# A change to a kernel

A Trainium2 kernel in raw Bass. Each change is traced through the code before it is run; then its result is given, and at the end why.

## The inputs

The reference program's inputs, by name, type and shape:

~~~text
L0_attn_x: float32 [16, 256, 128]
L0_attn_W: float32 [128, 384]
L0_attn_b: float32 [384]
L0_ffn_gamma_light: float32 [128]
L0_ffn_wq_light: float32 [128, 512]
L0_ffn_wkv_light: float32 [128, 1024]
L0_ffn_wo_light: float32 [512, 128]
L0_ffn_q_routing_token: float32 [128]
L0_ffn_kv_routing_token: float32 [128]
L0_ffn_gamma_heavy: float32 [128]
L0_ffn_wq_heavy: float32 [128, 512]
L0_ffn_wkv_heavy: float32 [1024, 128]
L0_ffn_wo_heavy: float32 [512, 128]
L0_c: float32 [16, 128]
L0_wmod: float32 [128, 768]
~~~

## The kernel

This version passes the check below. Parts that the changes do not touch are left out, as marked.

~~~python
from contextlib import ExitStack
import numpy as np
import concourse.bass as bass
from concourse import mybir
from concourse.alu_op_type import AluOpType as ALU
ACT = mybir.ActivationFunctionType
AX = mybir.AxisListType
F32 = mybir.dt.float32
F32R = mybir.dt.float32r
P = 128
B, N, D = 16, 256, 128
C = N // P
HEADS, DH = 8, 64
HID = HEADS * DH
# ... lines 15 to 21 left out
PAIRS = B // 2
def at_least(eng, sem, value):
    if isinstance(value, int) and value <= 0:
        return
    eng.wait_ge(sem, value)
def run_stages(eng, stages, units, first, last, extra=None):
    def step(p, k):
        for lag, f in stages:
            q, kk = p + (k - lag) // units, (k - lag) % units
            if isinstance(p, int) and not 0 <= q < PAIRS:
                continue
            f(q, kk)
        if extra is not None:
            extra(p, k)
    deepest = max(lag for lag, _ in stages)
    tail = -(-deepest // units)
    for p in range(first):
        for k in range(units):
            step(p, k)
    with eng.Fori(first, last) as p:
        for k in range(units):
            step(p, k)
    for p in range(last, PAIRS + tail):
        for k in range(units):
            step(p, k)
def adaln_routed_attention(nc, x, w_attn, b_attn, gamma_l, wq_l, wkv_l, wo_l, q_tok, kv_tok,
                           gamma_h, wq_h, wkv_h, wo_h, c, wmod, out):
    with ExitStack() as ctx:
# ... lines 50 to 53 left out
        ps = [ctx.enter_context(nc.psum_tensor(f"bank{i}", [P, 512], F32)) for i in range(8)]
# ... lines 55 to 81 left out
        VH_w = [sb(f"VH_w_{s}", [P, HID], F32R) for s in ("hi", "lo")]
# ... lines 83 to 85 left out
        R = 2 * B
# ... lines 87 to 101 left out
        selT = sb("selT", [P, 2, C, R])
# ... lines 103 to 161 left out
        xt = [[sb(f"xt{i}{s}", [P, N], F32R) for s in ("hi", "lo")] for i in two]
        xh = [sb(f"xh{i}", [P, C, D]) for i in two]
        U = [[sb(f"U{i}{s}", [P, HEADS, N], F32R) for s in ("hi", "lo")] for i in two]
        V = [sb(f"V{i}", [P, C, HID]) for i in two]
# ... lines 166 to 189 left out
        a = {n: sem("a_" + n) for n in (
            "xl", "hp", "hT", "qkp", "vp", "qkT", "v", "Sp", "sm", "nmx", "p", "PTp", "PT", "Op", "ri",
            "ao", "x1", "st", "mv", "ve", "rs", "nm", "hn", "hm", "h2", "ss", "ssc", "rn", "s4", "S", "xh",
            "xhd0", "xhd1", "xp", "xhi", "xlo")}
        r = {n: sem("r_" + n) for n in (
            "Sd", "Sp", "rows", "smax", "m", "t", "e", "ln", "na", "tf", "sc", "top", "left", "w1", "w", "selp",
            "selT", "cum", "pp", "pos")}
        lt = {n: sem("l_" + n) for n in (
            "xt0", "xt1", "up", "vp", "hi", "lo", "v", "Sp", "mx", "p", "ri", "pn", "PTp", "PT", "Op", "oT", "outp", "fin", "x")}
        hv = {n: sem("h_" + n) for n in (
            "xt0", "xt1", "G", "xqp", "xq", "gtp", "gt", "tp", "thi", "tlo", "vp", "v", "Sp", "mx", "p", "ri", "pn",
            "PTp", "PT", "Op", "oT", "outp", "rt", "scp", "fin", "ob", "out0", "out1")}
        block = ctx.enter_context(nc.Block())
        CD_FIRST = 8 * (PAIRS - 1) - CD_ITERS
        TOP_FIRST = CD_FIRST + CD_ITERS + 2
        def b_par(k):
            return k // 4
# ... lines 207 to 213 left out
        def _(sp):
# ... lines 215 to 228 left out
            with sp.Fori(0, PAIRS) as p:
# ... lines 230 to 234 left out
            def load_light(p, k):
                b = 2 * p + k
                at_least(sp, lt["Sp"], 4 * (b - 1))
                sp.dma_start(xt[k][0][:, :].bitcast(F32), XT_hi[:, b, :].bitcast(F32)).then_inc(lt[f"xt{k}"], 16)
                sp.dma_start(xt[k][1][:, :].bitcast(F32), XT_lo[:, b, :].bitcast(F32)).then_inc(lt[f"xt{k}"], 16)
            for k in range(2):
                load_light(0, k)
            with sp.Fori(1, PAIRS) as p:
# ... lines 243 to 245 left out
            for k in range(2):
                sp.wait_ge(a[f"xhd{k}"], 16 * PAIRS)
            def load_heavy(p, k):
                b = 2 * p + k
                at_least(sp, hv["vp"], 2 * (b - 1))
                at_least(sp, hv["xqp"], b - 1)
                sp.dma_start(xt[k][0][:, :].bitcast(F32), XT_hi[:, b, :].bitcast(F32)).then_inc(hv[f"xt{k}"], 16)
                sp.dma_start(xt[k][1][:, :].bitcast(F32), XT_lo[:, b, :].bitcast(F32)).then_inc(hv[f"xt{k}"], 16)
                sp.dma_start(xh[k][:, :, :].rearrange("p c d -> p (c d)"), xh_dram[b]).then_inc(hv[f"xt{k}"], 16)
# ... lines 255 to 261 left out
            with sp.Fori(2, PAIRS) as p:
# ... lines 263 to 265 left out
            for p in range(PAIRS - 2, PAIRS):
                for k in range(2):
                    store(p, k)
            for k in range(2):
                sp.wait_ge(hv[f"out{k}"], 16 * PAIRS)
        @block.gpsimd
        def _(pool):
# ... lines 273 to 288 left out
                               fill=MASKED, base=0, channel_multiplier=1).then_inc(g_tab, 1)
            pool.memset(log_k[0:B, :], float(np.log(np.float32(K_Q)))).then_inc(g_tab, 1)
            for n, (lo, hi) in enumerate(((0, 4 * C), (4 * C, B * C))):
                pool.wait_ge(ve1_done, n + 1)
                pool.tensor_tensor(rs1[:, lo:hi], ve1[:, lo:hi], neg_half[:, lo:hi], ALU.pow).then_inc(rs1_done, 1)
            def residual(p, k):
                b = 2 * p + k
                pool.wait_ge(a["ao"], 2 * b + 2)
                pool.tensor_tensor(X[:, b], X[:, b], ao[k][:, :, :], ALU.add).then_inc(a["x1"], 1)
            def ln2_rstd(p, k):
                pool.wait_ge(a["ve"], 2 * p + k + 1)
                at_least(pool, a["hn"], 2 * (2 * p + k - 1))
                pool.tensor_tensor(rs2[k][:, :], ve2[k][:, :], neg_half[:, 0:C], ALU.pow).then_inc(a["rs"], 1)
            def modulate(p, k):
                b = 2 * p + k
                pool.wait_ge(a["hn"], 2 * b + 2)
                if isinstance(b, int) and b == 0:
                    pool.wait_ge(mod_in, 16)
                pool.tensor_tensor(hm[k][:, :, :], hn[k][:, :, :],
                                   mod_bc[:, b, 1:2, :].broadcast_to([P, C, D]), ALU.mult).then_inc(a["hm"], 1)
                pool.wait_ge(a["hm"], b + 1)
                at_least(pool, a["ss"], 2 * (b - 1))
                at_least(pool, a["xh"], 2 * (b - 1))
                pool.tensor_tensor(h2[k][:, :, :], hm[k][:, :, :],
                                   mod_bc[:, b, 2:3, :].broadcast_to([P, C, D]), ALU.add).then_inc(a["h2"], 1)
            def rms(p, k):
                pool.wait_ge(a["ssc"], 2 * p + k + 1)
                at_least(pool, a["xh"], 2 * (2 * p + k - 1))
                pool.tensor_tensor(rn[k][:, :], ssc[k][:, :], neg_half[:, 0:C], ALU.pow).then_inc(a["rn"], 1)
            run_stages(pool, [(4, residual), (5, modulate), (4, ln2_rstd), (6, rms)], 2, 5, PAIRS)
            pool.wait_ge(a["xlo"], B)
            def normalise(p, k):
                g = 8 * p + k
                pool.wait_ge(lt["ri"], g + 1)
                q = pr[k % 4][:, :].rearrange("p (h t) -> p h t", h=4)
                pool.tensor_tensor(q, q, rinv[k % 4][:, :, None].broadcast_to([P, 4, P]), ALU.mult)\
                    .then_inc(lt["pn"], 1)
            def add_light(p, k):
                if k % 2 == 0:
                    return
                b, w = 2 * p + k // 4, k % 4 // 2
                pool.wait_ge(lt["fin"], 2 * b + w + 1)
                pool.tensor_tensor(X[:, b, w, :], X[:, b, w, :], tmp[w][:, 0, :], ALU.add).then_inc(lt["x"], 1)
            run_stages(pool, [(5, normalise), (9, add_light)], 8, 3, PAIRS)
            def normalise_h(p, k):
                g = 8 * p + k
                pool.wait_ge(hv["ri"], g + 1)
                q = pr[k % 4][:, :].rearrange("p (h t) -> p h t", h=2)
                pool.tensor_tensor(q, q, rinv[k % 4][:, 0:2, None].broadcast_to([P, 2, N]), ALU.mult)\
                    .then_inc(hv["pn"], 1)
            def add_heavy(p, k):
                if k % 4 != 3:
                    return
                b = 2 * p + k // 4
                pool.wait_ge(hv["fin"], 2 * b + 2)
# ... lines 344 to 350 stand in the diff
            act.dma_start(c_sb[:, :], c).then_inc(c_in, 16)
            act.dma_start(wmod_sb[:, :], wmod).then_inc(wmod_in, 16)
            act.dma_start(w_at[:, :], w_attn).then_inc(w_at_in, 16)
            act.dma_start(gam_col[:, 0:1], gamma_l.rearrange("(p a) -> p a", a=1)).then_inc(col_in, 16)
            act.dma_start(gam_col[:, 1:2], gamma_h.rearrange("(p a) -> p a", a=1)).then_inc(col_in, 16)
            act.dma_start(wq_raw[:, 0, :], wq_l).then_inc(wl_in, 16)
            act.dma_start(wkv_raw[:, :], wkv_l).then_inc(wl_in, 16)
            act.dma_start(wq_raw[:, 1, :], wq_h).then_inc(wh_in, 16)
            kv_rows = wkv_h.rearrange("(q i t m) d -> i t m q d", i=2, t=2, m=DH)
            for i in range(2):
                act.dma_start(wk_hT[i * DH:(i + 1) * DH, :, :], kv_rows[i, 0]).then_inc(wh_in, 16)
                act.dma_start(wv_hT[i * DH:(i + 1) * DH, :, :], kv_rows[i, 1]).then_inc(wh_in, 16)
            act.dma_start(wo_l_sb[:, :, :], wo_l.rearrange("(q p) d -> p q d", p=P)).then_inc(wo_in, 16)
            act.dma_start(wo_h_sb[:, :, :], wo_h.rearrange("(q p) d -> p q d", p=P)).then_inc(wo_in, 16)
            act.wait_ge(c_in, 16)
            act.activation(c_e[:, :], c_sb[:, :], ACT.Exp, scale=-1.0).then_inc(c_exp, 1)
            act.wait_ge(w_small, 2)
            act.wait_ge(col_sb, 2)
            rs1_bc = rs1[:, :].rearrange("p (b c) -> p b c", c=C)
            nm1_bc = nm1[:, :].rearrange("p (b c) -> p b c", c=C)
            def ln1(p, k):
                b = 2 * p + k
                if isinstance(b, int):
                    act.wait_ge(nm1_done, 1 if b < 4 else 2)
                at_least(act, a["hp"], b - 1)
                for i in range(C):
                    act.activation(xl[k][:, i, :], X[:, b, i, :], ACT.Identity, bias=nm1_bc[:, b, i:i + 1],
                                   scale=rs1_bc[:, b, i:i + 1]).then_inc(a["xl"], 1)
            def h_evac(p, k):
                b = 2 * p + k
                act.wait_ge(a["hp"], b + 1)
                at_least(act, a["vp"], b - 1)
                act.activation(hT[k][:, :], ps[0][:, 0:N], ACT.Identity, bias=modT[:, 0, bass.ds(b, 1)],
                               scale=modT[:, 1, bass.ds(b, 1)]).then_inc(a["hT"], 1)
            def ln2(p, k):
                b = 2 * p + k
                act.wait_ge(a["nm"], b + 1)
                at_least(act, a["hm"], b - 1)
                for i in range(C):
                    act.activation(hn[k][:, i, :], X[:, b, i, :], ACT.Identity, bias=nm2[k][:, i:i + 1],
                                   scale=rs2[k][:, i:i + 1]).then_inc(a["hn"], 1)
            def w_evac(p, k):
                n = 2 * p + k - 1
                if isinstance(n, int) and n in TRANSPOSED:
                    act.wait_ge(w_ps, n + 1)
                    dst = (wqT[:, 0], wkT[:, :, :], wqT[:, 1])[TRANSPOSED.index(n)]
                    act.activation(dst, ps[7][:, :].rearrange("p (q d) -> p q d", q=4), ACT.Copy).then_inc(w_tr, 1)
            def qk_evac(p, k):
                b = 2 * p + k
                act.wait_ge(a["qkp"], b + 1)
                at_least(act, a["Sp"], b - 1)
                act.activation(qT[k][:, :], ps[2][:, 0:N], ACT.Identity, bias=bq_sc[:, :], scale=ATTN_SCALE)\
                    .then_inc(a["qkT"], 1)
                act.activation(kT[k][:, :], ps[2][:, N:2 * N], ACT.Identity, bias=b_col[:, 1:2]).then_inc(a["qkT"], 1)
            def exps_a(p, k):
# ... lines 406 to 413 left out
            def pt_evac_a(p, k):
                b = 2 * p + k
                act.wait_ge(a["PTp"], b + 1)
                at_least(act, a["Op"], b - 1)
# ... lines 418 to 430 left out
            run_stages(act, [(2, qk_evac), (1, h_evac), (6, squares), (3, exps_a), (5, ln2), (0, ln1), (3, pt_evac_a),
                             (7, xt_hi)], 2, 5, PAIRS, extra=w_evac)
# ... lines 433 to 439 left out
            def u_hi(p, k):
                b, j = 2 * p + k // 4, k % 4
                act.wait_ge(lt["up"], 4 * b + j + 1)
                act.activation(U[b_par(k)][0][:, 2 * j:2 * j + 2, :], ps[j == 1][:, :].rearrange("p (h t) -> p h t", h=2),
                               ACT.Copy).then_inc(lt["hi"], 1)
            def v_evac_l(p, k):
# ... lines 446 to 448 left out
                act.wait_ge(lt["vp"], 2 * b + w + 1)
                at_least(act, lt["Op"], 4 * (b - 2) + 2 * (w + 1))
                act.activation(V[b_par(k)][:, w, :], ps[1][:, :], ACT.Copy).then_inc(lt["v"], 1)
            def o_evac(p, k):
                g, b, j = 8 * p + k, 2 * p + k // 4, k % 4
                w, half = j // 2, j % 2
                act.wait_ge(lt["Op"], g + 1)
                at_least(act, lt["outp"], 2 * b + w - 1)
                act.activation(oT[w][:, 2 * half:2 * half + 2, :],
                               ps[6][:, 0:2 * P].rearrange("p (q t) -> p q t", q=2), ACT.Copy).then_inc(lt["oT"], 1)
            def exps(p, k):
                g = 8 * p + k
                act.wait_ge(lt["mx"], g + 1)
                at_least(act, lt["PTp"], g - 3)
                for i in range(4):
                    act.activation(pr[k % 4][:, i * P:(i + 1) * P], ps[2 + k % 2][:, i * P:(i + 1) * P], ACT.Exp,
                                   bias=nmx[k % 4][:, i:i + 1],
                                   accum_out=sums[k % 4][:, i:i + 1]).then_inc(lt["p"], 1)
            def cd_act(p, k):
                u = 8 * p + k
                if not isinstance(p, int) or CD_FIRST <= u < CD_FIRST + CD_ITERS:
                    cd_sums(u - CD_FIRST)
                elif u == CD_FIRST + CD_ITERS + 1:
                    act.wait_ge(r["tf"], 1)
                    act.activation(score[:, :], cd_t[:, :], ACT.Exp).then_inc(r["sc"], 1)
            run_stages(act, [(7, o_evac), (1, v_evac_l), (0, u_hi), (0, cd_act), (3, exps)], 8, 3, PAIRS - 1)
            def xq_evac(p, k):
                if k % 4:
                    return
                b = 2 * p + k // 4
                act.wait_ge(hv["xqp"], b + 1)
                act.activation(xq[b_par(k)][:, :], ps[7][:, 0:NQ], ACT.Copy).then_inc(hv["xq"], 1)
            def gt_evac(p, k):
                if k % 4:
                    return
                b = 2 * p + k // 4
                act.wait_ge(hv["gtp"], b + 1)
                act.activation(GT[b_par(k)][:, :, :], ps[7][:, P:3 * P].rearrange("p (c t) -> p c t", c=C),
                               ACT.Copy).then_inc(hv["gt"], 1)
            def t_hi(p, k):
                g, j = 8 * p + k, k % 4
                act.wait_ge(hv["tp"], g + 1)
                act.activation(U[b_par(k)][0][:, 2 * j:2 * j + 2, 0:NQ],
                               ps[0][:, 0:2 * NQ].rearrange("p (h t) -> p h t", h=2), ACT.Copy).then_inc(hv["thi"], 1)
            def exps_h(p, k):
                g = 8 * p + k
                act.wait_ge(hv["mx"], g + 1)
                at_least(act, hv["PTp"], g - 3)
                for i in range(2):
                    act.activation(pr[k % 4][:, i * N:(i + 1) * N], ps[2 + k % 2][:, i * N:(i + 1) * N], ACT.Exp,
                                   bias=nmx[k % 4][:, i:i + 1],
                                   accum_out=sums[k % 4][:, i:i + 1]).then_inc(hv["p"], 1)
            def rt_evac(p, k):
                if k % 4 != 3:
                    return
                b = 2 * p + k // 4
                act.wait_ge(hv["outp"], b + 1)
                act.activation(rt[b_par(k)][:, :], ps[7][:, 0:D], ACT.Copy).then_inc(hv["rt"], 1)
            def pt_evac_h(p, k):
                g = 8 * p + k
                act.wait_ge(hv["PTp"], g + 1)
                at_least(act, hv["Op"], g - 1)
# ... lines 511 to 517 stand in the diff
            def triple(out, weights, moving, start=True, stop=True):
                pe.matmul(out, weights[1], moving[0], start=start, stop=False)
                pe.matmul(out, weights[0], moving[1], start=False, stop=False)
                return pe.matmul(out, weights[0], moving[0], start=False, stop=stop)
            pe.wait_ge(g_tab, 1)
            pe.wait_ge(c_act, 1)
            pe.transpose(ps[4][:, 0:B], c_s[:, :], ident[0:B, 0:B]).then_inc(cT_ps, 1)
            pe.wait_ge(cT_sb, 1)
            pe.wait_ge(wmod_in, 16)
            for j in range(2):
                mm = pe.matmul(ps[7][:, j * B:(j + 1) * B], wmod_sb[:, j * D:(j + 1) * D], cT[:, :],
                               start=True, stop=True)
            mm.then_inc(col_ps, 1)
            pe.matmul(ps[5][0:B, :], cT[:, :], wmod_sb[:, 2 * D:6 * D], start=True, stop=True).then_inc(row_ps, 1)
            pe.wait_ge(w_at_in, 16)
            def w_piece(p, k):
                n = 2 * p + k
                if not isinstance(n, int) or n >= len(W_PIECES):
                    return
                if n == 0:
                    pe.wait_ge(col_sb, 2)
                    pe.wait_ge(wl_in, 32)
                else:
                    pe.wait_ge(*evacuated(n - 1))
                if n == 4:
                    pe.wait_ge(wh_in, 80)
                what, light = W_PIECES[n].split()[0], "light" in W_PIECES[n]
                for q in range(4):
                    o = ps[7][:, q * P:(q + 1) * P]
                    if what == "wv":
                        mm = pe.transpose(o, wv_hT[:, q, :], ident[:, :])
                    elif what in ("wq", "wk"):
                        src = wkv_raw[:, 0:HID] if what == "wk" else wq_raw[:, 0 if light else 1, :]
                        mm = pe.transpose(o, src[:, q * P:(q + 1) * P], ident[:, :])
                    else:
                        r0 = DH * (what == "odd")
                        if light:
                            mm = pe.matmul(o, wkT[r0:r0 + DH, q, :], wqT[r0:r0 + DH, 0, q, :], start=True, stop=True)
                        else:
                            mm = pe.matmul(o, wqT[r0:r0 + DH, 1, q, :], wk_hT[r0:r0 + DH, q, :], start=True, stop=True)
                mm.then_inc(w_ps, 1)
            def h_transpose(p, k):
                b = 2 * p + k
                pe.wait_ge(a["xl"], 2 * b + 2)
                at_least(pe, a["hT"], b)
                for i in range(C):
                    mm = pe.transpose(ps[0][:, i * P:(i + 1) * P], xl[k][:, i, :], ident[:, :])
                mm.then_inc(a["hp"], 1)
            def query_key(p, k):
                b = 2 * p + k
                pe.wait_ge(a["hT"], b + 1)
                at_least(pe, a["qkT"], 2 * b)
                pe.matmul(ps[2][:, 0:N], w_at[:, 0:D], hT[k][:, :], start=True, stop=True)
                pe.matmul(ps[2][:, N:2 * N], w_at[:, D:2 * D], hT[k][:, :], start=True, stop=True).then_inc(a["qkp"], 1)
            def value_a(p, k):
# ... lines 573 to 577 left out
                mm.then_inc(a["vp"], 1)
# ... lines 579 to 591 left out
            def values_a(p, k):
# ... lines 593 to 598 left out
                pe.matmul(ps[6][:, P:2 * P], pta[k][:, 2 * P:3 * P], va[k][:, 1, :], start=False, stop=True)\
                    .then_inc(a["Op"], 1)
# ... lines 601 to 607 left out
            run_stages(pe, [(0, h_transpose), (2, value_a), (3, values_a), (1, scores_a), (0, query_key), (6, x_transpose),
                            (2, p_transpose_a)], 2, 5, PAIRS, extra=w_piece)
# ... lines 610 to 618 left out
            def project(p, k):
# ... lines 620 to 624 left out
                for i in range(2):
                    mm = triple(ps[j == 1][:, i * N:(i + 1) * N], [u[:, 2 * j + i, :] for u in U_w],
                                (XT_hi[:, b, :], XT_lo[:, b, :]))
                mm.then_inc(lt["up"], 1)
            def project_v(p, k):
                b, w, par = 2 * p + k // 4, k % 4 - 2, b_par(k)
# ... lines 631 to 636 left out
                pe.wait_ge(lt[f"xt{par}"], 32 * (p + 1))
                triple(ps[1][:, :], [t[:, w * P:(w + 1) * P] for t in xt[par]],
                       [v[:, :] for v in V_w]).then_inc(lt["vp"], 1)
            def scores(p, k):
                g, b, j, par = 8 * p + k, 2 * p + k // 4, k % 4, b_par(k)
# ... lines 642 to 644 left out
                triple(ps[2 + k % 2][:, :].rearrange("p (h t) -> p h t", h=4),
                       [t[:, w * P:(w + 1) * P] for t in xt[par]],
                       [u[:, 4 * half:4 * half + 4, w * P:(w + 1) * P] for u in U[par]]).then_inc(lt["Sp"], 1)
# ... lines 648 to 654 left out
            def values(p, k):
                g, b, j, par = 8 * p + k, 2 * p + k // 4, k % 4, b_par(k)
# ... lines 657 to 660 left out
                for q in range(2):
                    for i in range(2):
                        h = 4 * half + 2 * q + i
                        mm = pe.matmul(ps[6][i * DH:(i + 1) * DH, q * P:(q + 1) * P],
                                       V[par][:, w, h * DH:(h + 1) * DH],
                                       pt[k % 2][:, (2 * q + i) * P:(2 * q + i + 1) * P], start=True, stop=True)
                mm.then_inc(lt["Op"], 1)
            def out_light(p, k):
                if k % 2 == 0:
                    return
                g, b, w = 8 * p + k, 2 * p + k // 4, k % 4 // 2
                pe.wait_ge(lt["oT"], g + 1)
                at_least(pe, lt["fin"], 2 * b + w)
                for q in range(4):
                    mm = pe.matmul(ps[7][:, 0:D], oT[w][:, q, :], wo_l_sb[:, q, :], start=(q == 0), stop=(q == 3))
                mm.then_inc(lt["outp"], 1)
            run_stages(pe, [(3, scores), (0, project), (8, out_light), (5, p_transpose), (6, values), (0, project_v)],
                       8, 3, PAIRS - 1)
            pe.wait_ge(r["w"], 2)
            pe.wait_ge(lt["fin"], 2 * B)
            for n in range(2):
                for i in range(C):
                    mm = pe.transpose(ps[7][:, (n * C + i) * R:(n * C + i + 1) * R], wsel[:, n, i * P:(i + 1) * P],
                                      ident[0:R, 0:R])
            mm.then_inc(r["selp"], 1)
            pe.wait_ge(r["selT"], 1)
            pe.matmul(ps[7][:, 0:B], tri[:, :], selT[:, 1, 0, 0:B], start=True, stop=True)
            pe.matmul(ps[7][:, B:2 * B], tri[:, :], selT[:, 1, 1, 0:B], start=True, stop=False)
            pe.matmul(ps[7][:, B:2 * B], ones[:, :], selT[:, 1, 0, 0:B], start=False, stop=True).then_inc(r["cum"], 1)
            pe.wait_ge(r["pp"], 1)
            pe.wait_ge(lt["lo"], 4 * B)
            pe.wait_ge(lt["v"], 2 * B)
            pe.wait_ge(lt["p"], 32 * PAIRS)
            pe.wait_ge(lt["PT"], 8 * PAIRS)
            pe.wait_ge(lt["oT"], 8 * PAIRS)
            def gather(p, k):
                if k % 4:
                    return
                b, par = 2 * p + k // 4, b_par(k)
                pe.wait_ge(hv["G"], 2 * b + 2)
                pe.wait_ge(hv[f"xt{par}"], 48 * (p + 1))
                at_least(pe, hv["gt"], b - 1)
                for i in range(C):
                    mm = pe.matmul(ps[7][:, 0:NQ], xh[par][:, i, :], G[par][:, i, :], start=(i == 0), stop=(i == C - 1))
                mm.then_inc(hv["xqp"], 1)
            def g_transpose(p, k):
                if k % 4:
                    return
                b, par = 2 * p + k // 4, b_par(k)
                at_least(pe, hv["fin"], 2 * (b - 1))
                for i in range(C):
                    mm = pe.transpose(ps[7][:, P + i * P:P + (i + 1) * P], G[par][:, i, :], ident[:, :])
                mm.then_inc(hv["gtp"], 1)
            def project_h(p, k):
                g, b, j, par = 8 * p + k, 2 * p + k // 4, k % 4, b_par(k)
                pe.wait_ge(hv["xq"], b + 1)
                at_least(pe, hv["tlo"], g)
                for i in range(2):
# ... lines 719 to 729 stand in the diff
                at_least(pe, hv["p"], 2 * (g - 1))
                for i in range(2):
                    mm = triple(ps[2 + k % 2][:, i * N:(i + 1) * N], [u[:, 2 * j + i, 0:NQ] for u in U[par]],
                                (XT_hi[:, b, :], XT_lo[:, b, :]))
                mm.then_inc(hv["Sp"], 1)
            def p_transpose_h(p, k):
                g = 8 * p + k
                pe.wait_ge(hv["pn"], g + 1)
                at_least(pe, hv["PT"], g - 1)
                for i in range(4):
                    mm = pe.transpose(ps[4 + k % 2][:, i * P:(i + 1) * P], pr[k % 4][:, i * P:(i + 1) * P], ident[:, :])
                mm.then_inc(hv["PTp"], 1)
            def values_h(p, k):
                g, b, j, par = 8 * p + k, 2 * p + k // 4, k % 4, b_par(k)
                pe.wait_ge(hv["PT"], g + 1)
                pe.wait_ge(hv["v"], 2 * b + 2)
                at_least(pe, hv["oT"], g)
                for w in range(C):
                    for i in range(2):
                        h = 2 * j + i
                        mm = pe.matmul(ps[6][i * DH:(i + 1) * DH, 0:NQ], V[par][:, w, h * DH:(h + 1) * DH],
                                       pt[k % 2][:, (2 * i + w) * P:(2 * i + w + 1) * P],
                                       start=(w == 0), stop=(w == C - 1))
                mm.then_inc(hv["Op"], 1)
            def out_heavy(p, k):
                if k % 4 != 3:
                    return
                g, b, par = 8 * p + k, 2 * p + k // 4, b_par(k)
                pe.wait_ge(hv["oT"], g + 1)
# ... lines 759 to 764 stand in the diff
            def scatter(p, k):
                if k % 4 != 3:
                    return
                b, par = 2 * p + k // 4, b_par(k)
                pe.wait_ge(hv["rt"], b + 1)
                for i in range(C):
# ... lines 771 to 778 stand in the diff
                (me, ce), (mo, co) = (st[..., 1], st[..., 2]), (st[..., 4], st[..., 5])
                dve.tensor_tensor(t[0], me, mo, ALU.add).then_inc(three, 1)
                dve.tensor_tensor(t[1], me, mo, ALU.subtract).then_inc(three, 1)
                dve.tensor_tensor(t[2], ce, co, ALU.add).then_inc(three, 1)
                dve.wait_ge(three, 3 * base + 3)
                dve.tensor_scalar(mean, t[0], 0.5, None, ALU.mult).then_inc(six, 1)
                dve.scalar_tensor_tensor(t[3], t[1], 0.25, t[1], ALU.mult, ALU.mult).then_inc(six, 1)
                dve.tensor_scalar(t[4], t[2], 1.0 / D, LN_EPS, ALU.mult, ALU.add).then_inc(six, 1)
                dve.wait_ge(six, 3 * base + 3)
                dve.tensor_tensor(ve, t[3], t[4], ALU.add).then_inc(seven, 1)
            def stats1(i):
                dve.wait_ge(x_in[i], 16)
                for b in range(4 * i, 4 * i + 4):
                    for q in range(C):
                        dve.bn_stats(st1[:, b, q, :], X[:, b, q, :]).then_inc(st1_done, 1)
            def mean_var1(n, lo, hi):
                dve.wait_ge(st1_done, C * hi)
                mean_var(st1[:, lo:hi, :, :].rearrange("p b c s -> p (b c) s"), [t1[:, i, C * lo:C * hi] for i in range(5)],
                         mean1[:, C * lo:C * hi], ve1[:, C * lo:C * hi], mv1_sums, mv1_parts, ve1_done, n)
            def neg_mean_rstd(n, lo, hi):
                dve.wait_ge(rs1_done, n + 1)
                dve.scalar_tensor_tensor(nm1[:, C * lo:C * hi], mean1[:, C * lo:C * hi], -1.0, rs1[:, C * lo:C * hi],
                                         ALU.mult, ALU.mult).then_inc(nm1_done, 1)
            dve.wait_ge(c_exp, 1)
            dve.tensor_scalar(c_d[:, :], c_e[:, :], 1.0, None, ALU.add).then_inc(c_den, 1)
            dve.wait_ge(c_den, 1)
            dve.reciprocal(c_r[:, :], c_d[:, :]).then_inc(c_den, 1)
            dve.wait_ge(c_den, 2)
            dve.wait_ge(c_in, 16)
            dve.tensor_tensor(c_s[:, :], c_sb[:, :], c_r[:, :], ALU.mult).then_inc(c_act, 1)
            stats1(0)
            mean_var1(0, 0, 4)
            dve.wait_ge(cT_ps, 1)
            dve.tensor_copy(cT[:, :], ps[4][:, 0:B]).then_inc(cT_sb, 1)
            dve.wait_ge(col_in, 64)
            dve.tensor_scalar(gam_sc[:, :], gam_col[:, :], HEAD_SCALE, None, ALU.mult).then_inc(w_small, 1)
            dve.tensor_scalar(bq_sc[:, :], b_col[:, 0:1], ATTN_SCALE, None, ALU.mult).then_inc(w_small, 1)
            stats1(1)
            neg_mean_rstd(0, 0, 4)
            dve.wait_ge(col_ps, 1)
            dve.tensor_copy(modT[:, 0, :], ps[7][:, 0:B]).then_inc(col_sb, 1)
            dve.tensor_scalar(modT[:, 1, :], ps[7][:, B:2 * B], 1.0, None, ALU.add).then_inc(col_sb, 1)
            dve.wait_ge(row_ps, 1)
            dve.tensor_copy(mod_raw[:, :, :], ps[5][0:B, :].rearrange("b (j d) -> b j d", j=4)).then_inc(row_sb, 1)
            stats1(2)
            dve.wait_ge(row_sb, 1)
            gates = mod_raw[:, 0:4:3, :]
            dve.tensor_scalar(gate_s[:, :, :], gates, 0.0, 2.0, ALU.is_ge, ALU.mult).then_inc(gate_done, 1)
            dve.scalar_tensor_tensor(gate_a[:, :, :], gates, -1.0, gates, ALU.mult, ALU.max).then_inc(gate_done, 1)
            dve.tensor_copy(mod_fix[:, 2, :], mod_raw[:, 1, :]).then_inc(fix_done, 1)
            dve.tensor_scalar(mod_fix[:, 1, :], mod_raw[:, 2, :], 1.0, None, ALU.add).then_inc(fix_done, 1)
            dve.wait_ge(gate_done, 2)
            dve.tensor_scalar(gate_m[:, :, :], gate_a[:, :, :], 0.25, None, ALU.max).then_inc(gate_done, 1)
            dve.wait_ge(gate_done, 3)
            dve.scalar_tensor_tensor(mod_fix[:, 0:4:3, :], gate_s[:, :, :], -1.0, gate_m[:, :, :], ALU.add, ALU.mult)\
# ... lines 834 to 837 left out
            dve.tensor_scalar(v_big[:, 0, :], wkv_raw[:, HID:2 * HID], gam_col[:, 0:1], None, ALU.mult).then_inc(v_scaled, 1)
# ... lines 839 to 847 left out
            def w_prods(p, k):
# ... lines 849 to 857 left out
                elif n == 8:
                    dve.wait_ge(w_prod, 5)
                    dve.tensor_copy(VH_w[0][:, :], v_big[:, 1, :]).then_inc(w_hi, 1)
                    dve.wait_ge(w_hi, 3)
                    dve.tensor_tensor(VH_w[1][:, :], v_big[:, 1, :], VH_w[0][:, :].bitcast(F32), ALU.subtract)\
                        .then_inc(w_split, 1)
                elif n not in TRANSPOSED:
                    dve.wait_ge(w_ps, n + 1)
                    if n == 7:
                        dve.tensor_scalar(v_big[:, 1, :], ps[7][:, :], gam_col[:, 1:2], None, ALU.mult).then_inc(w_prod, 1)
                    else:
                        dst, j = (big, 0) if n < 4 else (T_w, 1)
                        i = int("odd" in W_PIECES[n])
                        dve.scalar_tensor_tensor(dst[:, i:HEADS:2, :], ps[7][:, :].rearrange("p (h d) -> p h d", h=4),
                                                 gam_sc[:, j:j + 1], gam_bc[:, j:j + 1, :].broadcast_to([P, 4, D]),
                                                 ALU.mult, ALU.mult).then_inc(w_prod, 1)
            def v_evac(p, k):
                b = 2 * p + k
                dve.wait_ge(a["vp"], b + 1)
                at_least(dve, a["Op"], b - 1)
# ... lines 878 to 891 left out
            def neg_max_a(p, k):
# ... lines 893 to 895 left out
                dve.tensor_scalar(nmxa[k][:, :], mxa[k][:, :], -1.0, None, ALU.mult).then_inc(a["nmx"], 1)
            def attn_out(p, k):
                b = 2 * p + k
                dve.wait_ge(a["ri"], b + 1)
                dve.wait_ge(a["Op"], b + 1)
# ... lines 901 to 903 left out
                for i in range(C):
                    dve.scalar_tensor_tensor(ao[k][:, i, :], ps[6][:, i * P:(i + 1) * P], rinva[k][:, i:i + 1],
                                             mod_bc[:, b, 0, :], ALU.mult, ALU.mult).then_inc(a["ao"], 1)
# ... lines 907 to 919 left out
            def neg_mean_rstd2(p, k):
# ... lines 921 to 923 left out
                dve.scalar_tensor_tensor(nm2[k][:, :], mv2[k][:, :, 0], -1.0, rs2[k][:, :], ALU.mult, ALU.mult)\
                    .then_inc(a["nm"], 1)
            def route(p, k):
                b = 2 * p + k
                dve.wait_ge(a["h2"], b + 1)
                for i in range(C):
                    for t in range(2):
                        dve.tensor_tensor_reduce(rprod[:, k, 2 * i + t, :], h2[k][:, i, :], tok_bc[:, t, :], 1.0, 0.0,
                                                 ALU.mult, ALU.add, s4[k][:, 2 * i + t:2 * i + t + 1])\
# ... lines 933 to 939 left out
                dve.tensor_copy(S_all[:, b, :, :], s4[k][:, :].rearrange("p (c t) -> p c t", c=C)).then_inc(a["S"], 1)
            def xhat(p, k):
# ... lines 942 to 945 left out
                for i in range(C):
                    dve.tensor_scalar(xhs[k][:, i, :], h2[k][:, i, :], rn[k][:, i:i + 1], float(D) ** 0.5,
                                      ALU.mult, ALU.mult).then_inc(a["xh"], 1)
# ... lines 949 to 953 left out
            run_stages(dve, [(2, scores_ready), (4, stats_ready), (3, recip), (2, mask_max), (4, aggregate), (4, var_eps),
                             (2, neg_max_a), (5, route), (3, attn_out), (4, neg_mean_rstd2), (5, keep_scores), (6, xhat),
                             (7, xt_lo), (2, v_evac), (3, ln2_stats)], 2, 5, PAIRS, extra=w_prods)
# ... lines 957 to 975 left out
            def u_lo(p, k):
                b, j, par = 2 * p + k // 4, k % 4, b_par(k)
                dve.wait_ge(lt["hi"], 4 * b + j + 1)
                dve.tensor_tensor(U[par][1][:, 2 * j:2 * j + 2, :], ps[j == 1][:, :].rearrange("p (h t) -> p h t", h=2),
                                  U[par][0][:, 2 * j:2 * j + 2, :].bitcast(F32), ALU.subtract).then_inc(lt["lo"], 1)
# ... lines 981 to 989 left out
            def pt_evac(p, k):
                g = 8 * p + k
                dve.wait_ge(lt["PTp"], g + 1)
                at_least(dve, lt["Op"], g - 1)
                dve.tensor_copy(pt[k % 2][:, :], ps[4 + k % 2][:, :]).then_inc(lt["PT"], 1)
            def finish_light(p, k):
                if k % 2 == 0:
                    return
                b, w = 2 * p + k // 4, k % 4 // 2
                dve.wait_ge(lt["outp"], 2 * b + w + 1)
                at_least(dve, lt["x"], 2 * b + w - 1)
                dve.tensor_tensor(tmp[w][:, 0, :], ps[7][:, 0:D], mod_bc[:, b, 3, :], ALU.mult).then_inc(lt["fin"], 1)
            def top_round(n):
                src = score if n == 0 else left[(n + 1) % 2]
                if n:
                    dve.wait_ge(r["left"], n)
                dve.max(top8[n % 2][:, :], src[:, :]).then_inc(r["top"], 1)
                dve.wait_ge(r["top"], n + 1)
                dve.match_replace(left[n % 2][:, :], top8[n % 2][:, :], src[:, :], -1.0).then_inc(r["left"], 1)
            def cd_dve(p, k):
                u = 8 * p + k
                if not isinstance(p, int) or CD_FIRST < u < CD_FIRST + CD_ITERS:
                    cd_next(u - CD_FIRST)
                elif u == CD_FIRST + CD_ITERS:
                    dve.wait_ge(r["ln"], CD_ITERS)
                    dve.tensor_scalar(cd_na[:, :], cd_ln[:, :], cd_m[:, :], log_k[:, :], ALU.add, ALU.subtract)\
                        .then_inc(r["na"], 1)
                    dve.wait_ge(r["na"], CD_ITERS)
                    dve.tensor_scalar(cd_t[:, :], s_rows[:, :], cd_na[:, :], 0.0, ALU.subtract, ALU.min).then_inc(r["tf"], 1)
                elif TOP_FIRST <= u < 8 * PAIRS:
                    if u == TOP_FIRST:
                        dve.wait_ge(r["sc"], 1)
                    for n in range(3 * (u - TOP_FIRST), min(3 * (u - TOP_FIRST + 1), NQ // 8)):
                        top_round(n)
                elif u == 8 * PAIRS:
                    dve.tensor_scalar(w1m[:, :], score[:, :], -1.0, 1.0, ALU.mult, ALU.add).then_inc(r["w1"], 1)
                    dve.wait_ge(r["w1"], 1)
                    dve.tensor_tensor(wsel[:, 0, :], score[:, :], w1m[:, :], ALU.add).then_inc(r["w"], 1)
                    dve.wait_ge(r["left"], NQ // 8)
                    dve.tensor_scalar(wsel[:, 1, :], left[(NQ // 8 - 1) % 2][:, :], -1.0, None, ALU.is_equal)\
                        .then_inc(r["w"], 1)
            run_stages(dve, [(5, recip), (9, finish_light), (1, u_lo), (6, pt_evac), (3, neg_max)], 8, 3, PAIRS - 1,
                       extra=cd_dve)
            dve.wait_ge(r["selp"], 1)
            dve.tensor_copy(selT[:, :, :, :].rearrange("p n c r -> p (n c r)"), ps[7][:, 0:2 * C * R]).then_inc(r["selT"], 1)
            dve.wait_ge(r["cum"], 1)
            dve.wait_ge(r["selT"], 1)
            dve.tensor_tensor(pos_p[:, :, :], ps[7][:, 0:C * B].rearrange("p (c b) -> p c b", c=C),
                              selT[:, 1, :, 0:B], ALU.mult).then_inc(r["pp"], 1)
            dve.wait_ge(r["pp"], 1)
            dve.tensor_scalar(pos[:, :, :], pos_p[:, :, :], -1.0, None, ALU.add).then_inc(r["pos"], 1)
            dve.wait_ge(r["pos"], 1)
            def one_hot(p, k):
                if k % 4:
                    return
                b, par = 2 * p + k // 4, b_par(k)
                at_least(dve, hv["gtp"], b - 1)
                for i in range(C):
                    dve.tensor_scalar(G[par][:, i, :], iota[:, :], pos[:, i, bass.ds(b, 1)], None, ALU.is_equal)\
                        .then_inc(hv["G"], 1)
            def t_lo(p, k):
                g, b, j, par = 8 * p + k, 2 * p + k // 4, k % 4, b_par(k)
                dve.wait_ge(hv["thi"], g + 1)
# ... lines 1053 to 1064 stand in the diff
                dve.tensor_reduce(nmx[k % 4][:, 0:2], ps[2 + k % 2][:, :].rearrange("p (h t) -> p h t", h=2), AX.X,
                                  ALU.max, negate=True).then_inc(hv["mx"], 1)
            def recip_h(p, k):
                g = 8 * p + k
                dve.wait_ge(hv["p"], 2 * g + 2)
                dve.reciprocal(rinv[k % 4][:, 0:2], sums[k % 4][:, 0:2]).then_inc(hv["ri"], 1)
            def o_evac_h(p, k):
                g, b, j, par = 8 * p + k, 2 * p + k // 4, k % 4, b_par(k)
                dve.wait_ge(hv["Op"], g + 1)
                at_least(dve, hv["outp"], b - 1)
                dve.tensor_copy(oT[par][:, j, :], ps[6][:, 0:NQ]).then_inc(hv["oT"], 1)
            def finish_heavy(p, k):
                if k % 4 != 3:
                    return
                b, par = 2 * p + k // 4, b_par(k)
                dve.wait_ge(hv["scp"], b + 1)
                at_least(dve, hv["ob"], b - 1)
                for i in range(C):
                    dve.scalar_tensor_tensor(tmp[par][:, i, :], ps[7][:, P + i * P:P + (i + 1) * P],
# ... lines 1084 to 1091 stand in the diff
def kernel(**inputs):
    import numpy as _np
    import concourse.bacc as _bacc
    from concourse import mybir as _mybir
    from concourse.bass_utils import run_bass_kernel_spmd as _run
    nc = _bacc.Bacc("TRN2", target_bir_lowering=False, num_devices=1)
    arrays, args = {}, []
    for name in _INS:
        arr = _np.ascontiguousarray(inputs[name])
        arrays[f"in_{name}"] = arr
        args.append(nc.dram_tensor(f"in_{name}", arr.shape, _mybir.dt.from_np(arr.dtype), kind="ExternalInput").ap())
    out = nc.dram_tensor("out", (B, N, D), F32, kind="ExternalOutput").ap()
    adaln_routed_attention(nc, *args, out)
    r = _run(nc, [arrays], core_ids=[0])
    return r.results[0]["out"]
~~~

## The check

Each version is built for the chip and then run in the instruction-level simulator with its race detector on. The run must end, and the outputs must be finite and agree with the reference within bounds. A version can fail by a data race, a semaphore race, a deadlock, NaN or inf, wrong values, a read of memory that it has not written, or a refusal by the build. The simulator fills memory that was never written with NaN and refuses most reads of bytes that still belong to an earlier tile.

## Change 1, to the kernel above

~~~diff
--- before.py
+++ after.py
@@ -344,7 +344,7 @@
                 at_least(pool, hv[f"out{b_par(k)}"], 16 * p)
                 pool.tensor_tensor(ob[b_par(k)][:, :, :], X[:, b], tmp[b_par(k)][:, :, :], ALU.add)\
                     .then_inc(hv["ob"], 1)
-            run_stages(pool, [(6, normalise_h), (11, add_heavy)], 8, 3, PAIRS)
+            run_stages(pool, [(3, normalise_h), (11, add_heavy)], 8, 3, PAIRS)
         @block.scalar
         def _(act):
             act.preload_act_table_set("natural_log_exp_and_others")
@@ -511,7 +511,7 @@
                 act.activation(pt[k % 2][:, :], ps[4 + k % 2][:, :], ACT.Copy).then_inc(hv["PT"], 1)
             act.wait_ge(lt["Op"], 8 * PAIRS)
             act.wait_ge(lt["PT"], 8 * PAIRS)
-            run_stages(act, [(8, pt_evac_h), (5, exps_h), (2, t_hi), (10, rt_evac), (7, gt_evac), (0, xq_evac)],
+            run_stages(act, [(0, xq_evac), (10, rt_evac), (5, pt_evac_h), (0, t_hi), (7, gt_evac), (2, exps_h)],
                        8, 3, PAIRS)
         @block.tensor
         def _(pe):
@@ -719,11 +719,13 @@
                     mm = pe.matmul(ps[0][:, i * NQ:(i + 1) * NQ], T_w[:, 2 * j + i, :], xq[par][:, :],
                                    start=True, stop=True)
                 mm.then_inc(hv["tp"], 1)
-                if j % 2:
-                    w = j // 2
-                    at_least(pe, hv["v"], 2 * b + w)
-                    triple(ps[1][:, :], [t[:, w * P:(w + 1) * P] for t in xt[par]],
-                           [v[:, :] for v in VH_w]).then_inc(hv["vp"], 1)
+            def project_vh(p, k):
+                b, w, par = 2 * p + k // 4, k % 4 // 2, b_par(k)
+                if k % 2 == 0:
+                    return
+                at_least(pe, hv["v"], 2 * b + w)
+                triple(ps[1][:, :], [t[:, w * P:(w + 1) * P] for t in xt[par]],
+                       [v[:, :] for v in VH_w]).then_inc(hv["vp"], 1)
             def scores_h(p, k):
                 g, b, j, par = 8 * p + k, 2 * p + k // 4, k % 4, b_par(k)
                 pe.wait_ge(hv["tlo"], g + 1)
@@ -759,6 +761,7 @@
                 pe.wait_ge(hv["xq"], min(b + 4, B) if isinstance(b, int) else b + 4)
                 if isinstance(b, int) and b + 4 > B:
                     pe.wait_ge(hv["gt"], min(b + 2, B))
+                    pe.wait_ge(hv["fin"], 2 * b)
                 for q in range(4):
                     mm = pe.matmul(ps[7][:, 0:D], oT[par][:, q, :], wo_h_sb[:, q, :], start=(q == 0), stop=(q == 3))
                 mm.then_inc(hv["outp"], 1)
@@ -771,8 +774,8 @@
                     mm = pe.matmul(ps[7][:, P + i * P:P + (i + 1) * P], GT[par][:, i, :], rt[par][:, :],
                                    start=True, stop=True)
                 mm.then_inc(hv["scp"], 1)
-            run_stages(pe, [(4, scores_h), (2, project_h), (8, values_h), (10, out_heavy), (11, scatter),
-                            (7, g_transpose), (7, p_transpose_h), (0, gather)], 8, 3, PAIRS)
+            run_stages(pe, [(6, values_h), (0, gather), (0, project_vh), (7, g_transpose), (4, p_transpose_h),
+                            (0, project_h), (9, out_heavy), (10, scatter), (1, scores_h)], 8, 3, PAIRS)
         @block.vector
         def _(dve):
             def mean_var(st, t, mean, ve, three, six, seven, base=0):
@@ -1053,12 +1056,14 @@
                 dve.tensor_tensor(U[par][1][:, 2 * j:2 * j + 2, 0:NQ],
                                   ps[0][:, 0:2 * NQ].rearrange("p (h t) -> p h t", h=2),
                                   U[par][0][:, 2 * j:2 * j + 2, 0:NQ].bitcast(F32), ALU.subtract).then_inc(hv["tlo"], 1)
-                if j % 2:
-                    w = j // 2
-                    dve.wait_ge(hv["vp"], 2 * b + w + 1)
-                    at_least(dve, hv["Op"], 4 * (b - 1))
-                    dve.tensor_scalar(V[par][:, w, :], ps[1][:, :], selT[:, 0, w, bass.ds(B + b, 1)], None, ALU.mult)\
-                        .then_inc(hv["v"], 1)
+            def v_evac_h(p, k):
+                b, w, par = 2 * p + k // 4, k % 4 // 2, b_par(k)
+                if k % 2 == 0:
+                    return
+                dve.wait_ge(hv["vp"], 2 * b + w + 1)
+                at_least(dve, hv["Op"], 4 * (b - 1))
+                dve.tensor_scalar(V[par][:, w, :], ps[1][:, :], selT[:, 0, w, bass.ds(B + b, 1)], None, ALU.mult)\
+                    .then_inc(hv["v"], 1)
             def neg_max_h(p, k):
                 g = 8 * p + k
                 dve.wait_ge(hv["Sp"], g + 1)
@@ -1084,8 +1089,8 @@
                                              selT[:, 0, i, bass.ds(b, 1)], mod_bc[:, b, 3, :], ALU.mult, ALU.mult)\
                         .then_inc(hv["fin"], 1)
             dve.wait_ge(lt["x"], 2 * B)
-            run_stages(dve, [(0, one_hot), (3, t_lo), (6, recip_h), (4, neg_max_h), (8, o_evac_h), (11, finish_heavy)],
-                       8, 3, PAIRS)
+            run_stages(dve, [(7, o_evac_h), (12, finish_heavy), (1, v_evac_h), (0, one_hot), (1, t_lo), (2, neg_max_h),
+                             (3, recip_h)], 8, 3, PAIRS)
 _INS = ["L0_attn_x", "L0_attn_W", "L0_attn_b", "L0_ffn_gamma_light", "L0_ffn_wq_light", "L0_ffn_wkv_light",
         "L0_ffn_wo_light", "L0_ffn_q_routing_token", "L0_ffn_kv_routing_token", "L0_ffn_gamma_heavy",
         "L0_ffn_wq_heavy", "L0_ffn_wkv_heavy", "L0_ffn_wo_heavy", "L0_c", "L0_wmod"]
~~~

### Trace

1. The hunks, in order.
 - Pool: `normalise_h` lag 6→3 (`pr`, `rinv`, `ri`, `pn`).
 - Activation: lags become xq 0, rt 10, pt 5, t_hi 0, gt 7, exps 2, in a new order (banks 0, 2 to 5, 7).
 - PE: the V product leaves `project_h` and becomes `project_vh` (`xt`, bank 1, `v`, `vp`).
 - `out_heavy` gains `pe.wait_ge(hv["fin"], 2 * b)` in the tail.
 - PE list: values 6, gather 0, vh 0, g_transpose 7, p_transpose 4, project 0, out 9, scatter 10, scores 1.
 - DVE: `v_evac_h` is split from `t_lo` (`V`, `selT`, bank 1).
 - DVE list: o_evac 7, finish 12, v_evac 1, one_hot 0, t_lo 1, neg_max 2, recip 3.

2. Loop bounds. With s = 8p+k, the deepest lag is 12, so tail = 2 and s runs to 79. `finish_heavy(15)` has g=63 and falls at s=75. In the Fori, p starts at 3 and the deepest q is 3+(0-12)//8 = 1, so no negative index arises. PE in the Fori at p=7 reaches `out_heavy` with b=12 at k=4, and `b + 4` = 16 is reachable. b=13 falls at s=64, an integer p, and takes the tail branch. Bounds hold.

3. Split functions: are index and guard the same? The old code ran at odd j with w=j//2. The new one returns on even k and uses w=k%4//2: k=1,3,5,7 give w=0,1,0,1. `vp` still counts 2 per b. The xt wait sits in `gather(b)` (`48 * (p + 1)`) at s=4b, and `project_vh` first runs at s=4b+1. The reload waits `vp` ≥ 2(b-1) and `xqp` ≥ b-1, covering the readers of batch b-2. `t_lo` still defines its own names.

4. Bank 1 and V. `project_vh` (b,w) waits `v` ≥ 2b+w, so the previous evacuation is complete; `v_evac_h` waits `vp` ≥ 2b+w+1. V[par] overwrites batch b-2 after `Op` ≥ 4(b-1), all of its values. `values_h` waits `v` ≥ 2b+2. For b=0 and 1 there is no Op wait, but the `vp` matmul is issued after the light values on PE, and the Trainium skill (TensorE page) states that matmuls complete in program order. Ordered.

5. Bank 7, shared by PE, Activation and DVE. A same-bank overlap would be an error by the Trainium skill (PSUM page), disjoint columns included, so every pair matters. PE order by m: s=4m `gather(m)`, then `out_heavy(m-3)`; s=4m+1 `scatter(m-3)`; s=4m+3 `g_transpose(m-1)`.
 - gather(m) waits `gt` ≥ m-1: transpose m-2 has been evacuated.
 - out_heavy(b=m-3) waits `xq` ≥ b+4 = m+1: gather(m) has been read out.
 - scatter waits `rt` ≥ b+1.
 - g_transpose(m-1) waits `fin` ≥ 2(m-2): finish(m-3) is complete.
 Start: g_transpose(0) at s=7 follows gather(1) at s=4, and `project_h` at s=4 waits `xq` ≥ 2. Closed.

6. Bank 7 tail. out_heavy(13) at s=64 follows g_transpose(14) at 63, and `gt` ≥ 15 closes it. scatter(13) at 65, g_transpose(15) at 67 with `fin` ≥ 28. out_heavy(14) at 68: `gt` ≥ 16. out_heavy(15) at 72 follows scatter(14) at 69 with no transpose between; does a DVE read of bank 7 overlap it? The added `fin` ≥ 30 means finish(14) is complete. GT[par] and rt[par] rewrites follow `gtp`/`outp` increments that come after scatter(b-2).

7. Bank 0 and U. `project_h(g)` waits `tlo` ≥ g, t_lo waits `thi`, and t_hi waits `tp`, so the three engines alternate. `scores_h(g)` waits `tlo` ≥ g+1 and so sees both U halves. U[par] of b-2 was read by scores at steps 4(b-2)+j+1, before project_h(b) on PE; `tp` carries that order. xq[par] is protected the same way through `xqp`.

8. Four-slot buffers with shorter lags. Does exps overwrite `pr` or `sums` early? exps(g) waits `PTp` ≥ g-3, so p_transpose(g-4) is complete, and that waited `pn`, which followed `ri`. Thus pr, sums and rinv of g-4 are free. neg_max(g) follows Sp(g), for which scores waited `p` ≥ 2(g-1): exps(g-2) is complete, covering nmx[g%4] and banks 2+k%2. pt waits `Op` ≥ g-1, banks 4/5 wait `PT` ≥ g-1, bank 6 waits `oT` ≥ g.

9. Deadlock, checked as latest step needed.
 - PE step s: values(s-6) needs pt_evac at Activation s-1 and o_evac(s-7) at DVE s, whose producer is PE s-1.
 - gather(s/4) needs one_hot at DVE s; one_hot(b) waits `gtp` ≥ b-1, PE 4b-1.
 - p_transpose(s-4) needs Pool s-1, from recip at DVE s-1, from exps at Activation s-2.
 - project_h(s) needs t_lo(s-1) at DVE s, which needs t_hi at Activation s-1.
 - out_heavy needs xq at Activation s, first in its list, fed by gather earlier in PE step s.
 - scatter needs rt of the same step, fed by PE s-1.
 - scores(s-1) needs t_lo at DVE s and exps(s-3) at Activation s-1, fed by neg_max at DVE s-1 from scores at PE s-2.
 DVE's first five items at step s need only PE s-1 or Activation s-1. Every edge goes back.

10. V under the same test: v_evac(b,0) at DVE 4b+2 wants `Op` ≥ 4b-4, i.e. values(4b-5) at PE 4b+1, whose oT need is o_evac(4b-6) at DVE 4b+1. Backward again. project_vh (b,1) at PE 4b+3 needs DVE 4b+2.

11. Pool and SP. add_heavy(b) is at Pool 4b+14 but waits fin from DVE 4b+15. Does this forward edge form a cycle? DVE s+1 needs at most PE s and Activation s, while PE s needs Pool s-1, which needs DVE s-1 through add_heavy of Pool s-2. No cycle. finish(b) needs `ob` ≥ b-1, Pool 4b+6. For SP, a load of b behind the store of b-4 needs DVE 4b-1 and serves PE 4b; the interleaving lines of SP are left out and unchanged.

12. Phase change: PE waits lt `lo`, `v`, `p`, `PT`, `oT` and `fin`; Activation waits `Op` and `PT`; DVE waits `x`. These run before any stage, so smaller lags do not bypass them. Operand kinds are unchanged.

13. Weighing. No fault was found. The riskiest new access is out_heavy(15) writing bank 7 right after scatter(14) in the tail, closed by `pe.wait_ge(hv["fin"], 2 * b)`. The remaining doubt is the unprinted SP ordering. The forecast is a pass.

Verdict before the run: it passes the check (chance of passing: 92 in 100).

### Result

The version passed the check.

## Why change 1 passed

A near version failed with a data race:

~~~text
PsumBankConflict: PSUM bank conflict (core 0): DVE READ(bank7) and the earlier PE WRITE(bank7) both use PSUM bank 7, partitions 0-31, and nothing orders them: the earlier instruction is PE instruction #2891 and engine DVE is only synchronized with PE instructions through #2887.
Prior Instruction I-5452 :  PE Matmult out=[dt.float32@bank7_set:[[512, 128], [1, 128]]] in=[dt.float32@wo_h_sb_set+384:[[512, 128], [1, 128]], dt.float32@oT1_set+384:[[512, 128], [1, 128]]] start_tensor_calc=False stop_tensor_calc=True tile_size=(128, 128) tile_position=(0, 0)  update:S[h_outp]++1
[cut]
~~~

From that version to this one:

~~~diff
--- before.py
+++ after.py
@@ -762,4 +762,5 @@
                 if isinstance(b, int) and b + 4 > B:
                     pe.wait_ge(hv["gt"], min(b + 2, B))
+                    pe.wait_ge(hv["fin"], 2 * b)
                 for q in range(4):
                     mm = pe.matmul(ps[7][:, 0:D], oT[par][:, q, :], wo_h_sb[:, q, :], start=(q == 0), stop=(q == 3))
~~~

The weakest place is bank 7 in the tail. `scatter` puts batch 14's result in columns `P` onward, `finish_heavy` reads it on DVE, and `out_heavy(15)` then writes `ps[7][:, 0:D]`.

For earlier batches, `g_transpose` and its wait on `fin` sit between. After `scatter(14)` at step 69 no transpose remains before `out_heavy(15)` at step 72.

In the earlier kernel, `hv["oT"]` reaching 64 also covered this. `o_evac_h(63)` ran at DVE step 71, behind `finish_heavy(14)` at 70. The new lags 7 and 12 put them at 70 and 71, so `oT` no longer implies that the read is done. `pe.wait_ge(hv["fin"], 2 * b)` asks for 30, both increments of batch 14, and restores the order.

The near version lacks only that line. Its message names a DVE read and a PE write of bank 7. The write uses `oT1_set+384` and `wo_h_sb_set+384`, the q=3 matmul of an odd batch. The DVE instruction is not printed; `finish_heavy(14)` is the likely one. Synchronisation through #2887 against #2891 fits the four `out_heavy` matmuls being unordered.

The rule that two engines need ordering on one bank comes from the message. The PSUM page adds that disjoint columns still collide. The chip was not run.

The trace in hindsight. The forecast was right. Step 6 decided it: it found the missing transpose before `out_heavy(15)` and closed the gap with `fin` ≥ 30. It did not say why the line became necessary, namely that `o_evac_h(63)` moved ahead of `finish_heavy(14)` on DVE.

Step 9 is false in "DVE's first five items at step s need only PE s-1 or Activation s-1". `finish_heavy`, the second item, also has `at_least(dve, hv["ob"], b - 1)`, a Pool wait. Step 11 repeats the slip in "DVE s+1 needs at most PE s and Activation s", but then supplies the missing wait: Pool step 4b+6 against DVE step 4b+15, so the conclusion stands.

Step 11's pairing of a load of b with a store of b-4 rested on left-out SP lines. The pass settles that doubt for the simulator only.

To carry over. When pipeline lags change, list which bank readers were covered only because they preceded another increment on the same engine queue, and recheck the tail, where stages whose waits helped have already ended.
